# A change to a kernel

A Trainium2 kernel in raw Bass. Each change is traced through the code before it is run; then its result is given, and at the end why.

## The inputs

From the reference program:

~~~python
kernel_name = 'mk_macaron_d1_jaxref_r8_19df3a'
~~~

The reference program's inputs, by name, type and shape:

~~~text
L0_attn_x: float32 [2, 1024, 256]
L0_attn_Wq: float32 [256, 256]
L0_attn_Wk: float32 [256, 256]
L0_attn_Wv: float32 [256, 256]
L0_attn_Wo: float32 [256, 256]
L0_attn_Wg1: float32 [256, 16]
L0_attn_Wg2: float32 [16, 256]
L0_attn_norm_weight: float32 [256]
L0_ffn_gate_weight: float32 [32, 256]
L0_ffn_w1: float32 [32, 128, 256]
L0_ffn_w2: float32 [32, 256, 128]
L0_ffn_w3: float32 [32, 128, 256]
L0_ffn_sw1: float32 [256, 256]
L0_ffn_sw2: float32 [256, 256]
L0_ffn_sw3: float32 [256, 256]
~~~

## The kernel

This version passes the check below. Parts that the changes do not touch are left out, as marked.

~~~python
import numpy as np
import concourse.bass as bass
from concourse import mybir
from contextlib import ExitStack
F32 = mybir.dt.float32
F16 = mybir.dt.float16
I32 = mybir.dt.int32
ALU = mybir.AluOpType
ACT = mybir.ActivationFunctionType
AX = mybir.AxisListType
P = 128
B, N, H = 2, 1024, 256
T = B * N
NT = T // P
KC = H // P
E, I = 32, 128
NG, TOPG, TOPK = 8, 3, 6
EG = E // NG
# ... lines 19 to 22 left out
ST = (T * TOPG + NG * (P - 1)) // P
# ... lines 24 to 41 left out
def wait(eng, sem, value):
    if not (isinstance(value, int) and value <= 0):
        eng.wait_ge(sem, value)
# ... lines 45 to 49 left out
class Chain:
# ... lines 51 to 56 left out
    def loop(self, turns, steps, body, start=0):
        before = self.n
        with self.eng.Fori(start, start + turns) as it:
# ... lines 60 to 63 left out
def program(nc, x_in, w13_in, w2_in, gate_in, sw13_in, sw2_in, wqkv_in, wg2_in, wo_in, nw_in,
            const_in, out, table, y_table):
    ctx = ExitStack()
    with ctx:
# ... lines 68 to 71 left out
        bank = [ctx.enter_context(nc.psum_tensor(f"bank{i}", [P, 512], F32)) for i in range(8)]
        x = sb("x", [P, NT * H])
        weights = sb("weights", [P, NG * WG + E * H])
        w13, w2 = weights[:, 0:NG * WG].bitcast(F16), weights[:, NG * WG:]
        h_scale = sb("h_scale", [P, 1], I32)
# ... lines 77 to 97 left out
        ch, chp = Chain(nc.vector, sem("s_ch")), Chain(nc.gpsimd, sem("s_chp"))
        s_x = [sem(f"s_x{q}") for q in range(4)]
        s_raw = [sem(f"s_raw{q}") for q in range(NG // 2)]
# ... lines 101 to 112 left out
        def load_w13(sp):
            for g in range(NG):
                sp.dma_start(raw13(g), w13_in[:, g * WG:(g + 1) * WG]).then_inc(s_raw[g // 2], 16)
        def load_w2(sp, split):
            for g in range(NG - SHIFT, NG):
                at = (g + SHIFT - NG) * WG
# ... lines 119 to 124 left out
        def inverse_root(chp, out, value, width, eps, ready):
            chp(nc.gpsimd.tensor_tensor(out[:, 0:width], value, eps, ALU.add))
            nc.gpsimd.tensor_tensor(out[:, 0:width], out[:, 0:width], half[:, 0:width], ALU.pow).then_inc(ready, 1)
        def normalise(out, i, mv, rs):
            return nc.vector.tensor_scalar(out, x[:, bass.ds(i * H, H)], mv[:, 0:1], rs[:, 0:1],
                                           ALU.subtract, ALU.mult)
        def ffn(f, then):
            with ExitStack() as mem:
# ... lines 133 to 136 left out
                slots = sb("slots", [P, ST], I32)
                combine = sb("combine", [P, NT * TOPG], I32)
                group = sb("group", [P, ST], I32)
# ... lines 140 to 142 left out
        def route(f, sem, slots, combine, group):
            with ExitStack() as mem:
# ... lines 145 to 153 left out
                s_sq, s_sum, s_scale, s_up, s_hi, s_lo, s_lov = (
                    (sem(n) for n in ("s_sq", "s_sum", "s_scale", "s_up", "s_hi", "s_lo", "s_lov")) if f == 0
                    else [None] * 7)
                squares, total = sb("squares", [P, NG]), sb("total", [P, 1])
                exponent, w_scale = sb("exponent", [P, 1], I32), sb("w_scale", [P, 1], I32)
                s_d, s_e, s_wt, s_wst = sem("s_d"), sem("s_e"), sem("s_wt"), sem("s_wst")
                s_gm, s_pos, s_oh, s_idx = sem("s_gm"), sem("s_pos"), sem("s_oh"), sem("s_idx")
                s_ones, s_h, s_hc, s_g, s_y, s_yc, s_xa = (
                    sem(n) for n in ("s_ones", "s_h", "s_hc", "s_g", "s_y", "s_yc", "s_xa"))
                E16, G16, W3 = NT * E, NT * NG, NT * TOPG
                sc, msk, t1, t2, wts, ones = (sb(n, [P, E16]) for n in ("sc", "msk", "t1", "t2", "wts", "ones"))
                top, red, red2 = sb("top", [P, NT * 8]), sb("red", [P, NT]), sb("red2", [P, NT])
                gm, gs, slot = (sb(n, [P, G16]) for n in ("gm", "gs", "slot"))
                gm16, before16 = sb("gm16", [P, G16], F16), sb("before16", [P, P], F16)
                ones16, iota16 = sb("ones16", [P, P], F16), sb("iota16", [P, P], F16)
                start, end = sb("start", [P, NG]), sb("end", [P, NG])
                inti, intj = sb("inti", [P, W3], I32), sb("intj", [P, W3], I32)
                lo, hi, slot3 = (sb(n, [P, W3]) for n in ("lo", "hi", "slot3"))
                oh = [sb(f"oh{u}", [P, TOPG * (P + ST)], F16) for u in range(2)]
                cmp = sb("cmp", [P, ST * NG])
                s1, s3, gT = (sb(n, [P, KS * TB]) for n in ("s1", "s3", "gT"))
                ys = [sb(f"ys{u}", [P, H]) for u in range(2)]
                bT, bL, bPos, bIdx, bH = bank[0], bank[1], bank[2], bank[3], bank[4:8]
                bTs = (bank[0], bank[2])
                def v3(ap, k):
                    return ap.rearrange("p (t k) -> p t k", k=k)
                def wide(ap, k):
                    return ap.unsqueeze(2).broadcast_to([P, ap.shape[1], k])
                with nc.Block() as block:
                    @block.sync
                    def _(sp):
                        if f == 0:
                            load_all(sp)
                        for u in range(R):
                            sp.sem_inc(s_st[u], 16)
                        with sp.Fori(0, NT // R) as it:
                            for u in range(R):
                                wait(sp, s_xn, it * R + u + 1)
                                sp.dma_start(table[bass.ds((it * R + u) * P, P), 0:H], xn[u][:, :]
                                             ).then_inc(s_st[u], 16)
                        if f == 0:
                            load_w13(sp)
                            load_w2(sp, s_lov)
                        wait(sp, s_wt, 1)
                        sp.dma_start(table.rearrange("(t p) r -> p t r", p=P)[:, :, H:ROW], v3(wts[:, :], E)
                                     ).then_inc(s_wst, 16)
                        for u in range(R):
                            wait(sp, s_st[u], NT // R * 16 + 16)
                        wait(sp, s_wst, 16)
                    @block.gpsimd
                    def _(pool):
                        if f == 0:
                            nc.gpsimd.memset(half[:, :], -0.5)
                            nc.gpsimd.memset(eps_ln[:, :], LN_EPS)
                            chp(nc.gpsimd.memset(eps_rms[:, :], RMS_EPS))
                        def rstd(i, u):
                            wait(pool, s_var, i + 1)
                            inverse_root(chp, rs[u], mv[u][:, 1:2], 1, eps_ln[:, :], s_rstd)
                        def keep(i, u):
                            hold(pool, s_xt, i + 3, s_held)
                            nc.gpsimd.tensor_copy(
                                xnT[:, :].rearrange("p (c t) -> p c t", c=KC)[:, :, bass.ds(i * P, P)],
                                xt[u][:, :].rearrange("p (c t) -> p c t", c=KC)).then_inc(s_xnT, 1)
                        rstd(0, 0)
                        rstd(1, 1)
                        def body(it):
                            for u in range(R):
                                rstd(it * R + u + 2, (u + 2) % R)
                                keep(it * R + u, u)
                        chp.loop(NT // R - 1, R, body)
                        for u in range(R):
                            if u + 2 < R:
                                rstd(NT - R + u + 2, u + 2)
                            keep(NT - R + u, u)
                        def low(g):
                            wait(pool, s_hi, g + 1)
                            up, down = half13(g, 0), half13(g, 1)
                            nc.gpsimd.tensor_tensor(w13[:, down:down + WG], raw13(g), w13[:, up:up + WG], ALU.subtract
                                                    ).then_inc(s_lo, 1)
                        for it in range(T // TB):
                            if f == 0:
                                low(it)
                            wait(pool, s_hc, it + 1)
                            wait(pool, s_y, it * 4)
                            nc.gpsimd.tensor_tensor(gT[:, :], s1[:, :], s3[:, :], ALU.mult).then_inc(s_g, 1)
                            for u in range(4):
                                i = it * 4 + u
                                wait(pool, s_yc, i + 1)
                                nc.gpsimd.tensor_tensor(x[:, i * H:(i + 1) * H], x[:, i * H:(i + 1) * H],
                                                        ys[u % 2][:, :], ALU.add).then_inc(s_xa, 1)
                    @block.scalar
                    def _(act):
                        act.sem_inc(s_xt, 2)
                        with act.Fori(0, NT // R) as it:
                            for u in range(R):
                                i = it * R + u
                                wait(act, s_tr, i + 1 + R)
                                wait(act, s_lg, i + 1)
                                wait(act, s_xnT, i + 1)
                                nc.scalar.copy(xt[u][:, :], bTs[u % 2][:, 0:H]).then_inc(s_xt, 1)
                        wait(act, s_d, 1)
                        nc.scalar.activation(sc[:, :], t1[:, :], ACT.Exp).then_inc(s_e, 1)
                        def evacuate(it):
                            wait(act, s_h, it + 1)
                            wait(act, s_g, it)
                            for k in range(KS):
                                nc.scalar.activation(s1[:, k * TB:(k + 1) * TB], bH[k][:, :], ACT.Silu)
                            for k in range(KS):
                                last = nc.scalar.copy(s3[:, k * TB:(k + 1) * TB], bH[KS + k][:, :])
                            last.then_inc(s_hc, 1)
                        def outputs(it):
                            for u in range(4):
                                i = it * 4 + u
                                wait(act, s_y, i + 1)
                                wait(act, s_xa, i - 1)
                                nc.scalar.mul(ys[u % 2][:, :], bT[:, 0:H], 0.5).then_inc(s_yc, 1)
                        def square(g):
                            wait(act, s_raw[g // 2], 32)
                            nc.scalar.activation(w13[:, g * WG:(g + 1) * WG], raw13(g), ACT.Square,
                                                 accum_out=squares[:, g:g + 1]).then_inc(s_sq, 1)
                        def high(g):
                            wait(act, s_scale, 1)
                            wait(act, s_lo, g - SHIFT + 1)
                            scale = w_scale[:, :].bitcast(F32)
                            if g < SHIFT:
                                nc.scalar.activation(raw13(g), raw13(g), ACT.Copy, scale=scale).then_inc(s_up, 1)
                                wait(act, s_up, g + 1)
                                scale = 1.0
                            nc.scalar.activation(w13[:, half13(g, 0):half13(g, 0) + WG], raw13(g), ACT.Copy,
                                                 scale=scale).then_inc(s_hi, 1)
                        if f == 0:
                            for g in range(NG):
                                square(g)
                        for it in range(T // TB):
                            evacuate(it)
                            if it:
                                outputs(it - 1)
                            if f == 0:
                                high(2 * it)
                                high(2 * it + 1)
                        outputs(T // TB - 1)
                    @block.vector
                    def _(dve):
                        dve.sem_inc(s_xnT, R)
                        def stats(i, u, q):
                            if f == 0 and u == 0:
                                wait(dve, s_x[q], 16)
                            statistics(dve, ch, i, st[u], mv[u], s_var)
                        def norm(i, u, q):
                            wait(dve, s_tr, i + 1)
                            wait(dve, s_st[u], q * 16 + 16)
                            wait(dve, s_rstd, i + 1)
                            normalise(xn[u][:, :], i, mv[u], rs[u]).then_inc(s_xn, 1)
                        stats(0, 0, 0)
                        stats(1, 1, 0)
                        if f == 0:
                            for q in range(1, NT // R):
                                wait(dve, s_x[q], 16)
                        def body(it):
                            for u in range(R):
                                statistics(dve, ch, it * R + u + 2, st[(u + 2) % R], mv[(u + 2) % R], s_var)
                                norm(it * R + u, u, it)
                        ch.loop(NT // R - 1, R, body)
                        for u in range(R):
                            if u + 2 < R:
                                statistics(dve, ch, NT - R + u + 2, st[u + 2], mv[u + 2], s_var)
                            norm(NT - R + u, u, NT // R - 1)
                        wait(dve, s_c, 32)
                        nc.vector.tensor_copy(before16[:, :], c("before"))
                        nc.vector.tensor_copy(iota16[:, :], c("iota"))
                        nc.vector.memset(ones16[:, :], 1.0)
                        nc.vector.memset(ones[:, :], 1.0).then_inc(s_ones, 1)
                        wait(dve, s_ones, 1)
                        wait(dve, s_lg, NT + R)
                        lg = v3(bL[:, 0:E16], E)
                        ch(nc.vector.tensor_reduce(red[:, :], lg, AX.X, ALU.max))
                        nc.vector.tensor_tensor(v3(t1[:, :], E), lg, wide(red[:, :], E), ALU.subtract
                                                ).then_inc(s_d, 1)
                        wait(dve, s_e, 1)
# ... lines 333 to 338 stand in the diff
                                last = nc.vector.max(top[:, 8 * i:8 * i + 8], val[:, n * i:n * (i + 1)])
                            ch(last)
                            kth = v3(top[:, :], 8)[:, :, k - 1:k].broadcast_to([P, NT, n])
                            ch(nc.vector.tensor_tensor(m, v, kth, ALU.is_gt))
                            ch(nc.vector.tensor_tensor(v3(a, n), v, kth, ALU.is_equal))
                            ch(nc.vector.tensor_reduce(red[:, :], m, AX.X, ALU.add))
                            ch(nc.vector.tensor_tensor_scan(b, ones[:, 0:NT * n], a, 0.0, ALU.mult, ALU.add))
                            ch(nc.vector.tensor_reduce(red2[:, :], v3(a, n), AX.X, ALU.add))
                            ch(nc.vector.tensor_tensor(red2[:, :], v3(b, n)[:, :, n - 1], red2[:, :], ALU.subtract))
                            ch(nc.vector.tensor_tensor(red2[:, :], red2[:, :], red[:, :], ALU.subtract))
                            ch(nc.vector.tensor_scalar(red2[:, :], red2[:, :], float(k), None, ALU.add))
                            ch(nc.vector.tensor_tensor(v3(b, n), v3(b, n), wide(red2[:, :], n), ALU.is_le))
                            ch(nc.vector.tensor_tensor(a, a, b, ALU.mult))
                            ch(nc.vector.tensor_tensor(mask, mask, a, ALU.add))
# ... lines 353 to 367 stand in the diff
                        ch(nc.vector.tensor_scalar(inti[:, 0:NG], inti[:, 0:NG], 7, None, ALU.arith_shift_right))
                        ch(nc.vector.tensor_copy(start[:, :], inti[:, 0:NG]))
                        ch(nc.vector.tensor_tensor_scan(end[:, :], ones[:, 0:NG], start[:, :], 0.0, ALU.mult, ALU.add))
                        ch(nc.vector.tensor_tensor(start[:, :], end[:, :], start[:, :], ALU.subtract))
                        ch(nc.vector.tensor_scalar(start[:, :], start[:, :], float(P), None, ALU.mult))
                        ch(nc.vector.tensor_tensor(v3(slot[:, :], NG), v3(bPos[:, 0:G16], NG),
                                                   start[:, :].unsqueeze(1).broadcast_to([P, NT, NG]), ALU.add))
                        ch(nc.vector.tensor_tensor_scan(t1[:, 0:G16], ones[:, 0:G16], gm[:, :], 0.0, ALU.mult, ALU.add))
                        ch(nc.vector.tensor_tensor(v3(t1[:, 0:G16], NG), v3(t1[:, 0:G16], NG),
                                                   wide(c("rank0"), NG), ALU.subtract))
                        for k in range(TOPG):
                            ch(nc.vector.scalar_tensor_tensor(t2[:, 0:G16], t1[:, 0:G16], float(k), gm[:, :],
                                                              ALU.is_equal, ALU.mult))
                            ch(nc.vector.tensor_tensor(t2[:, 0:G16], t2[:, 0:G16], slot[:, :], ALU.mult))
                            ch(nc.vector.tensor_reduce(v3(slot3[:, :], TOPG)[:, :, k], v3(t2[:, 0:G16], NG),
                                                       AX.X, ALU.add))
                        ch(nc.vector.tensor_copy(combine[:, :], slot3[:, :]))
                        ch(nc.vector.tensor_scalar(inti[:, :], combine[:, :], P - 1, None, ALU.bitwise_and))
                        ch(nc.vector.tensor_scalar(intj[:, :], combine[:, :], 7, None, ALU.arith_shift_right))
# ... lines 387 to 393 stand in the diff
                                    col = it * (2 * TOPG) + (u * TOPG + k)
                                    nc.vector.tensor_scalar(oh[u][:, k * P:(k + 1) * P], iota16[:, :],
                                                            lo[:, bass.ds(col, 1)], None, ALU.is_equal)
                                    last = nc.vector.tensor_scalar(
                                        oh[u][:, TOPG * P + k * ST:TOPG * P + (k + 1) * ST], iota16[:, 0:ST],
# ... lines 399 to 404 stand in the diff
                                up, down = half13(g, 0), half13(g, 1)
                                nc.vector.scalar_tensor_tensor(
                                    w13[:, down:down + WG], raw13(g), w_scale[:, :].bitcast(F32), w13[:, up:up + WG],
                                    ALU.mult, ALU.subtract).then_inc(s_lov, 1)
                        cm = cmp[:, :].rearrange("p (s g) -> p s g", g=NG)
                        ch(nc.vector.tensor_tensor(cm, c("iota", 0, ST).unsqueeze(2).broadcast_to([P, ST, NG]),
                                                   end[:, :].unsqueeze(1).broadcast_to([P, ST, NG]), ALU.is_ge))
                        ch(nc.vector.tensor_reduce(t1[:, 0:ST], cm, AX.X, ALU.add))
                        ch(nc.vector.tensor_scalar(t1[:, 0:ST], t1[:, 0:ST], float(NG - 1), None, ALU.min))
                        ch(nc.vector.tensor_copy(group[:, :], t1[:, 0:ST]))
                        ch(nc.vector.tensor_tensor(v3(sc[:, :], EG), v3(sc[:, :], EG), wide(gm[:, :], EG), ALU.mult))
                        choose(msk[:, :], sc[:, :], E, TOPK)
                        ch(nc.vector.tensor_tensor(wts[:, :], sc[:, :], msk[:, :], ALU.mult))
                        ch(nc.vector.tensor_reduce(red[:, :], v3(wts[:, :], E), AX.X, ALU.add))
                        ch(nc.vector.tensor_scalar(red[:, :], red[:, :], 1e-20, None, ALU.add))
                        ch(nc.vector.reciprocal(red[:, :], red[:, :]))
                        ch(nc.vector.tensor_scalar(red[:, :], red[:, :], 0.5, h_scale[:, :].bitcast(F32),
                                                   ALU.mult, ALU.mult))
                        nc.vector.tensor_tensor(v3(wts[:, :], E), v3(wts[:, :], E), wide(red[:, :], E),
                                                ALU.mult).then_inc(s_wt, 1)
                        wait(dve, s_idx, NT + 2)
                        ch(nc.vector.tensor_copy(slots[:, :], bIdx[:, 0:ST]))
                    @block.tensor
                    def _(pe):
                        pe.sem_inc(s_tr, R)
                        pe.sem_inc(s_lg, R)
                        pe.sem_inc(s_idx, 2)
                        wait(pe, s_c, 32)
                        def transpose_tile(i, u):
                            wait(pe, s_xn, i + 1)
                            wait(pe, s_xt, i + 1)
                            for k in range(KC):
                                last = nc.tensor.transpose(bTs[u % 2][:, k * P:(k + 1) * P],
                                                           xn[u][:, k * P:(k + 1) * P], ident)
                            last.then_inc(s_tr, 1)
                        def logits(i, u):
                            wait(pe, s_xt, i + 3)
                            for k in range(KC):
                                last = nc.tensor.matmul(bL[:, bass.ds(i * E, E)], xt[u][:, k * P:(k + 1) * P],
                                                        gate[:, k * E:(k + 1) * E],
                                                        start=(k == 0), stop=(k == KC - 1))
                            last.then_inc(s_lg, 1)
                        transpose_tile(0, 0)
                        with pe.Fori(0, NT // R - 1) as it:
                            for u in range(R):
                                transpose_tile(it * R + (u + 1), (u + 1) % R)
                                logits(it * R + u, u)
                        for u in range(R):
                            if u < R - 1:
                                transpose_tile(NT - R + u + 1, u + 1)
                            logits(NT - R + u, u)
                        def shared_in(it, m):
                            if it == 0 and m == 0:
                                wait(pe, s_xnT, NT + R)
                                wait(pe, s_small, N_SMALL * 16)
                            wait(pe, s_hc, it)
                            for k in range(KC):
                                last = nc.tensor.matmul(
                                    bH[m][:, :], sw13[:, k * 2 * SI + m * P:k * 2 * SI + (m + 1) * P],
                                    xnT[:, k * T + it * TB:k * T + (it + 1) * TB],
                                    start=(k == 0), stop=(k == KC - 1))
                            if m == 2 * KS - 1:
                                last.then_inc(s_h, 1)
                        def shared_out(it, u):
                            wait(pe, s_g, it + 1)
                            wait(pe, s_yc, it * 4 + u)
                            for k in range(KS):
                                last = nc.tensor.matmul(bT[:, 0:H], gT[:, k * TB + u * P:k * TB + (u + 1) * P],
                                                        sw2[:, k * H:(k + 1) * H],
                                                        start=(k == 0), stop=(k == KS - 1))
                            last.then_inc(s_y, 1)
                        def ranks():
                            wait(pe, s_gm, 1)
                            nc.tensor.matmul(bPos[:, 0:G16], before16[:, :], gm16[:, :],
                                             start=True, stop=False, skip_group_check=True)
                            for j in range(NT):
                                cols = gm16[:, j * NG:(j + 1) * NG]
                                if j < NT - 1:
                                    nc.tensor.matmul(v3(bPos[:, (j + 1) * NG:G16], NG), ones16[:, :],
                                                     cols.unsqueeze(1).broadcast_to([P, NT - 1 - j, NG]),
                                                     start=False, stop=False, skip_group_check=True)
                                last = nc.tensor.matmul(bPos[:, G16:G16 + NG], ones16[:, :], cols,
                                                        start=False, stop=(j == NT - 1), skip_group_check=True)
                            last.then_inc(s_pos, 1)
                        def tokens_of_slots(i):
                            wait(pe, s_oh, i + 1)
                            for k in range(TOPG):
                                last = nc.tensor.matmul(
                                    bIdx[:, 0:ST], oh[i % 2][:, k * P:(k + 1) * P],
                                    oh[i % 2][:, TOPG * P + k * ST:TOPG * P + (k + 1) * ST],
                                    start=(i == 0 and k == 0), stop=(i == NT - 1 and k == TOPG - 1))
                            last.then_inc(s_idx, 1)
                        pieces = [(shared_in, 0, m) for m in range(4)]
                        for it in range(1, T // TB):
                            pieces += [(shared_in, it, m) for m in range(4)]
                            pieces += [(shared_out, it - 1, u) for u in range(4)]
                        pieces += [(shared_out, T // TB - 1, u) for u in range(4)]
                        def some(n):
                            for piece, it, part in pieces[:n]:
# ... lines 504 to 517 stand in the diff
        def experts(f, sem, slots, group):
            with ExitStack() as mem:
                def sb(name, shape, dt=F32):
                    return mem.enter_context(nc.sbuf_tensor(f"{name}_{f}", shape, dt))
                rows = [sb(f"rows{u}", [P, ROW]) for u in range(R)]
                window = [sb(f"window{u}", [P, R], I32) for u in range(2)]
                xh, xl = ([sb(f"{n}{u}", [P, H], F16) for u in range(2)] for n in ("exh", "exl"))
                s1 = [sb(f"es{u}", [P, EG * I]) for u in range(2)]
                g = [sb(f"eg{u}", [P, EG * I]) for u in range(2)]
                gT = [sb(f"egT{u}", [P, EG * I]) for u in range(2)]
                y = [sb(f"ey{u}", [P, H]) for u in range(R)]
                s_win = sem("s_win")
                s_rows = [sem(f"s_rows{u}") for u in range(R)]
                s_free = sem("s_free")
                s_xp, s_xh, s_xt, s_h, s_s, s_g, s_gp, s_gt, s_yp, s_y = (
                    sem(n) for n in ("e_xp", "e_xh", "e_xt", "e_h", "e_s", "e_g", "e_gp", "e_gt", "e_yp", "e_y"))
                s_yst = [sem(f"s_yst{u}") for u in range(R)]
                bX, bG, bY = bank[0], bank[1], bank[2]
                bH1, bH3 = bank[4:6], bank[6:8]
                with nc.Block() as block:
                    @block.gpsimd
                    def _(pool):
                        with pool.Fori(0, ST // (2 * R)) as it:
                            for w in range(2):
                                nc.gpsimd.tensor_copy(window[w][:, :], slots[:, bass.ds(it * 2 * R + w * R, R)]
                                                      ).then_inc(s_win, 1)
                                wait(pool, s_win, it * 2 + w + 1)
                                for u in range(R):
                                    hold(pool, s_free, it * 2 * R + w * R + u + 1, s_held)
                                    pool.indirect_dma_start(
                                        out=rows[u][:, :], out_offset=None, in_=table,
                                        in_offset=bass.IndirectOffsetOnAxis(ap=window[w][:, u:u + 1], axis=0)
                                    ).then_inc(s_rows[u], 16)
                    @block.tensor
                    def _(pe):
                        def weights(t):
                            return pe.value_load(group[0:1, bass.ds(t, 1)], min_val=0, max_val=NG - 1)
                        def transpose_in(t, u, q):
                            wait(pe, s_rows[u], (q + 1) * 16)
                            wait(pe, s_xt, t + 1)
                            for k in range(KC):
                                last = nc.tensor.transpose(bX[:, k * P:(k + 1) * P],
                                                           rows[u][:, k * P:(k + 1) * P], ident)
                            last.then_inc(s_xp, 1)
                        def up(t, u):
                            gr = weights(t)
                            wait(pe, s_xt, t + 2)
                            wait(pe, s_g, t + 1)
                            for m, b in enumerate((bH1[u % 2], bH3[u % 2])):
                                for k in range(KC):
                                    for x16, part in ((xh, 0), (xh, 1), (xl, 0)):
                                        last = nc.tensor.matmul(
                                            b[:, :], x16[u % 2][:, k * P:(k + 1) * P],
                                            w13[:, bass.ds(gr * (2 * WG) + (part * WG + (k * 2 + m) * EG * I), EG * I)],
                                            start=(k == 0 and x16 is xh and part == 0),
                                            stop=(k == KC - 1 and x16 is xl))
                            last.then_inc(s_h, 1)
                        def transpose_mid(t, u):
                            wait(pe, s_g, t + 3)
                            wait(pe, s_gt, t + 1)
                            for k in range(EG):
                                last = nc.tensor.transpose(bG[:, k * I:(k + 1) * I],
                                                           g[u % 2][:, k * I:(k + 1) * I], ident)
                            last.then_inc(s_gp, 1)
                        def down(t, u):
                            gr = weights(t)
                            wait(pe, s_gt, t + 2)
                            wait(pe, s_y, t + 1)
                            for k in range(EG):
                                last = nc.tensor.matmul(bY[:, 0:H], gT[u % 2][:, k * I:(k + 1) * I],
                                                        w2[:, bass.ds(gr * EG * H + k * H, H)],
                                                        start=(k == 0), stop=(k == EG - 1))
                            last.then_inc(s_yp, 1)
                        def step(t, u, q, mid=True, out=True, ahead=True):
# ... lines 592 to 602 left out
                        with pe.Fori(1, ST // R - 1) as it:
# ... lines 604 to 611 left out
                    def _(act):
# ... lines 613 to 617 left out
                        def step(t, u, yq, out=True, tile=True, ahead=True):
                            if tile and ahead:
                                copy_in(t + 1, u + 1)
                            if tile:
                                wait(act, s_h, t + 1)
                                wait(act, s_g, t + 1)
                                nc.scalar.activation(s1[u % 2][:, :], bH1[u % 2][:, :], ACT.Silu,
                                                     scale=h_scale[:, :].bitcast(F32)).then_inc(s_s, 1)
# ... lines 626 to 632 left out
                        with act.Fori(1, ST // R - 1) as it:
# ... lines 634 to 640 left out
                    def _(dve):
# ... lines 642 to 645 left out
                        def low_in(t, u):
                            wait(dve, s_xh, t + 1)
                            wait(dve, s_h, t - 1)
                            nc.vector.scalar_tensor_tensor(xl[u % 2][:, :], bX[:, 0:H], X_SCALE, xh[u % 2][:, :],
                                                           ALU.mult, ALU.subtract).then_inc(s_xt, 1)
                        def product(t, u):
                            gr = dve.value_load(group[0:1, bass.ds(t, 1)], min_val=0, max_val=NG - 1)
                            wait(dve, s_s, t + 1)
                            wait(dve, s_gp, t - 1)
                            for k in range(EG):
                                last = nc.vector.scalar_tensor_tensor(
                                    g[u % 2][:, k * I:(k + 1) * I], s1[u % 2][:, k * I:(k + 1) * I],
                                    rows[u][:, bass.ds(gr * EG + (H + k), 1)], bH3[u % 2][:, k * I:(k + 1) * I],
                                    ALU.mult, ALU.mult)
# ... lines 660 to 675 left out
                        with dve.Fori(1, ST // R - 1) as it:
# ... lines 677 to 682 left out
                    def _(sp):
                        for u in range(R):
                            sp.sem_inc(s_yst[u], 16)
                        with sp.Fori(0, ST // R) as it:
# ... lines 687 to 692 left out
        def gather_back(combine):
# ... lines 694 to 696 left out
            with ExitStack() as mem:
                rows = [mem.enter_context(nc.sbuf_tensor(f"back{u}_{f}", [P, H], F32)) for u in range(2 * TOPG)]
                window = [mem.enter_context(nc.sbuf_tensor(f"bwin{u}_{f}", [P, TOPG], I32)) for u in range(2)]
                s_win, s_add, s_out = sem("b_win"), sem("b_add"), sem("s_out")
                s_rows = [sem(f"b_rows{u}") for u in range(2)]
                with nc.Block() as block:
                    @block.gpsimd
                    def _(pool):
                        with pool.Fori(0, NT // 2) as it:
# ... lines 706 to 716 left out
                    def _(dve):
                        dve.sem_inc(s_add, 2)
                        def body(it):
                            for u in range(2):
                                xs = x[:, bass.ds((it * 2 + u) * H, H)]
                                wait(dve, s_rows[u], (it + 1) * TOPG * 16)
                                for k in range(TOPG):
                                    ch(nc.vector.tensor_tensor(xs, xs, rows[u * TOPG + k][:, :], ALU.add))
# ... lines 725 to 727 left out
                    def _(sp):
                        with sp.Fori(0, NT) as i:
# ... lines 730 to 732 left out
        def attention(combine):
            with ExitStack() as mem:
# ... lines 735 to 740 left out
                st, mv, rstd, window = pair("st", 6), pair("mv", 2), pair("rstd", 1), [
                    mem.enter_context(nc.sbuf_tensor(f"awin{b}", [P, TOPG], I32)) for b in range(B)]
# ... lines 743 to 749 left out
                s_win, s_add = sem("win"), sem("add")
# ... lines 751 to 770 left out
                with nc.Block() as block:
                    @block.tensor
                    def _(pe):
                        def loop(first, end, body):
                            with pe.Fori(first, end) as n:
# ... lines 776 to 866 left out
                    def _(act):
                        def loop(first, end, body):
                            with act.Fori(first, end) as n:
# ... lines 870 to 912 left out
                    def _(pool):
# ... lines 914 to 928 left out
                        def swapped(n, b, j):
                            wait(pool, qk_ok, j + 3)
                            hold(pool, rot_ok, j + 1, s_held)
                            for a in range(2):
                                o, i = a * HD // 2, (1 - a) * HD // 2
                                s = const[:, bass.ds(n * HD + (CONST["sin"][0] + o), HD // 2)]
                                last = nc.gpsimd.tensor_tensor(
                                    heads(swap[b][:, :])[:, :, o:o + HD // 2], heads(qk[b][:, :])[:, :, i:i + HD // 2],
                                    s.unsqueeze(1).broadcast_to([P, 2 * HEADS, HD // 2]), ALU.mult)
                            last.then_inc(swap_ok, 1)
                        def decayed_k(n, b, j):
                            wait(pool, rot_ok, j + 3)
                            wait(pool, o_ok, j + 1)
                            nc.gpsimd.tensor_tensor(heads(kd[b][:, :]), heads(rot[b][:, H:2 * H]),
                                                    c("decay_k").unsqueeze(2).broadcast_to([P, HEADS, HD]), ALU.mult
                                                    ).then_inc(kd_ok, 1)
                        def decayed_q(n, b, j):
                            wait(pool, qt_ok, j + 2)
                            wait(pool, o_ok, j + 1)
                            nc.gpsimd.tensor_tensor(qd[b][:, :], qT[b][:, :], c("decay_q"), ALU.mult).then_inc(qd_ok, 1)
# ... lines 949 to 954 left out
                    def _(dve):
# ... lines 956 to 960 left out
                        def add_rows(n, b, j):
# ... lines 962 to 964 left out
                            for k in range(TOPG):
                                ch(nc.vector.tensor_tensor(xs, xs, back[k][b][:, :], ALU.add))
# ... lines 967 to 972 left out
                        def silu(n, b, j):
                            wait(dve, sig_ok, j + 2)
                            wait(dve, swap_ok, j + 1)
                            nc.vector.tensor_tensor(qk[b][:, :], sig[:, :], bQK[:, :], ALU.mult).then_inc(qk_ok, 1)
                        def cosine(n, b, j):
# ... lines 978 to 981 left out
                            nc.vector.tensor_tensor(heads(rot[b][:, :]), heads(qk[b][:, :]),
                                                    cos.unsqueeze(1).broadcast_to([P, 2 * HEADS, HD]), ALU.mult
                                                    ).then_inc(cos_ok, 1)
                        def rotate(n, b, j):
                            wait(dve, cos_ok, j + 1)
                            wait(dve, swap_ok, j + 3)
                            nc.vector.tensor_tensor(rot[b][:, :], rot[b][:, :], swap[b][:, :], ALU.add).then_inc(rot_ok, 1)
                        def decay_scores(p):
                            def stage(n, b, j):
# ... lines 991 to 994 left out
                                nc.vector.tensor_tensor(score[b][:, r * 4 * P:(r + 1) * 4 * P], bS[p % 2][:, :],
                                                        c("decay", r * 4 * P, (r + 1) * 4 * P), ALU.mult
                                                        ).then_inc(sm_ok, 1)
                            return stage
                        def gated(n, b, j):
                            wait(dve, o_ok, j + 3)
                            wait(dve, sg_ok, j + 2)
                            nc.vector.tensor_tensor(outer[:, :].rearrange("p (k c) -> p k c", k=KC),
                                                    bO[:, 0:H].rearrange("p (k c) -> p k c", k=KC),
                                                    c("block").unsqueeze(1).broadcast_to([P, KC, P]), ALU.mult)
                            ch(nc.vector.tensor_tensor(xg[b][:, :], xg[b][:, :], bO[:, H:2 * H], ALU.mult))
                            for k in range(KC):
                                s = state[b][:, k * P:(k + 1) * P]
                                nc.vector.scalar_tensor_tensor(s, s, c("decay_c", k, k + 1), outer[:, k * P:(k + 1) * P],
                                                               ALU.mult, ALU.add).then_inc(ch.sem, 1)
                            ch.n, ch.k = ch.n + KC, ch.k + KC
                            wait(dve, ch.sem, ch.n)
                            ch(nc.vector.scalar_tensor_tensor(outer[:, :], xg[b][:, :], 1.0 / HD, xg[b][:, :],
                                                              ALU.mult, ALU.mult))
                            dve.sem_inc(u_ok, 1)
                            nc.vector.tensor_reduce(ms[b][:, :], heads(outer[:, :]), AX.X, ALU.add).then_inc(ms_ok, 1)
                        def scale_heads(n, b, j):
                            wait(dve, rs_ok, j + 1)
                            nc.vector.tensor_tensor(heads(xg[b][:, :]), heads(xg[b][:, :]),
                                                    rs[b][:, :].unsqueeze(2).broadcast_to([P, HEADS, HD]), ALU.mult
                                                    ).then_inc(xg_ok, 1)
                        def add(n, b, j):
                            wait(dve, wo_ok, j + 3)
                            xs = x[:, bass.ds((n + b * CH) * H, H)]
                            nc.vector.tensor_tensor(xs, xs, bGate[:, 0:H], ALU.add).then_inc(xa_ok, 1)
                        mask = [decay_scores(p) for p in range(4)]
                        run([(norm, 1), (mask[0], -1), (mask[1], -1), (silu, 0), (scale_heads, -2), (cosine, 0),
                             (mask[2], -1), (mask[3], -1), (rotate, 0), (add_rows, 2), (gated, -1), (add, -2)],
# ... lines 1028 to 1057 left out
def kernel(**inputs):
# ... lines 1059 to 1063 left out
    w13 = np.stack([a["w1"], a["w3"]]).reshape(2, NG, EG, I, KC, P).transpose(5, 1, 4, 0, 2, 3)
# ... lines 1065 to 1086 left out
~~~

## The check

Each version is built for the chip and then run in the instruction-level simulator with its race detector on. The run must end, and the outputs must be finite and agree with the reference within bounds. A version can fail by a data race, a semaphore race, a deadlock, NaN or inf, wrong values, a read of memory that it has not written, or a refusal by the build. The simulator fills memory that was never written with NaN and refuses most reads of bytes that still belong to an earlier tile.

## Change 1, to the kernel above

~~~diff
--- before.py
+++ after.py
@@ -333,6 +333,15 @@
                         ch(nc.vector.tensor_reduce(red[:, :], v3(sc[:, :], E), AX.X, ALU.add))
                         ch(nc.vector.reciprocal(red[:, :], red[:, :]))
                         ch(nc.vector.tensor_tensor(v3(sc[:, :], E), v3(sc[:, :], E), wide(red[:, :], E), ALU.mult))
+                        def scales():
+                            wait(dve, s_sum, 1)
+                            ch(nc.vector.tensor_reduce(total[:, :], bPos[:, 0:NG], AX.X, ALU.add))
+                            ch(nc.vector.tensor_scalar(exponent[:, :], total[:, :].bitcast(I32), 24, None,
+                                                       ALU.arith_shift_right))
+                            nc.vector.tensor_scalar(w_scale[:, :], exponent[:, :], -2.0 ** 23, 204 * 2.0 ** 23,
+                                                    ALU.mult, ALU.add).then_inc(s_scale, 1)
+                            ch(nc.vector.tensor_scalar(h_scale[:, :], exponent[:, :], 2.0 ** 23, 39 * 2.0 ** 23,
+                                                       ALU.mult, ALU.add))
                         def choose(mask, val, n, k):
                             v, m, a, b = v3(val, n), v3(mask, n), t1[:, 0:NT * n], t2[:, 0:NT * n]
                             for i in range(NT):
@@ -353,15 +362,6 @@
                         ch(nc.vector.tensor_reduce(gs[:, :], v3(sc[:, :], EG), AX.X, ALU.max))
                         choose(gm[:, :], gs[:, :], NG, TOPG)
                         nc.vector.tensor_copy(gm16[:, :], gm[:, :]).then_inc(s_gm, 1)
-                        if f == 0:
-                            wait(dve, s_sum, 1)
-                            ch(nc.vector.tensor_reduce(total[:, :], bIdx[:, 0:NG], AX.X, ALU.add))
-                            ch(nc.vector.tensor_scalar(exponent[:, :], total[:, :].bitcast(I32), 24, None,
-                                                       ALU.arith_shift_right))
-                            nc.vector.tensor_scalar(w_scale[:, :], exponent[:, :], -2.0 ** 23, 204 * 2.0 ** 23,
-                                                    ALU.mult, ALU.add).then_inc(s_scale, 1)
-                            ch(nc.vector.tensor_scalar(h_scale[:, :], exponent[:, :], 2.0 ** 23, 39 * 2.0 ** 23,
-                                                       ALU.mult, ALU.add))
                         wait(dve, s_pos, 1)
                         ch(nc.vector.tensor_scalar(start[:, :], bPos[:, G16:G16 + NG], float(P - 1), None, ALU.add))
                         ch(nc.vector.tensor_copy(inti[:, 0:NG], start[:, :]))
@@ -387,7 +387,7 @@
                         ch(nc.vector.tensor_copy(lo[:, :], inti[:, :]))
                         ch(nc.vector.tensor_copy(hi[:, :], intj[:, :]))
                         token0 = CONST["token"][0]
-                        with dve.Fori(0, NT // 2) as it:
+                        def ones_of(it):
                             for u in range(2):
                                 wait(dve, s_idx, it * 2 + u + 1)
                                 for k in range(TOPG):
@@ -399,6 +399,12 @@
                                         hi[:, bass.ds(col, 1)], const[:, bass.ds(it * 2 + (token0 + u), 1)],
                                         ALU.is_equal, ALU.mult)
                                 last.then_inc(s_oh, 1)
+                        with dve.Fori(0, NT // 4) as it:
+                            ones_of(it)
+                        if f == 0:
+                            scales()
+                        with dve.Fori(NT // 4, NT // 2) as it:
+                            ones_of(it)
                         if f == 0:
                             for g in range(SHIFT, NG):
                                 wait(dve, s_hi, g + 1)
@@ -504,14 +510,13 @@
                                 piece(it, part)
                             del pieces[:n]
                         some(4)
-                        if f == 0:
-                            wait(pe, s_sq, NG)
-                            wait(pe, s_ones, 1)
-                            nc.tensor.matmul(bIdx[:, 0:NG], ones[:, 0:P], squares[:, :], start=True, stop=True
-                                             ).then_inc(s_sum, 1)
                         ranks()
                         some(6)
                         for i in range(NT):
+                            if f == 0 and i == NT // 2:
+                                wait(pe, s_sq, NG)
+                                nc.tensor.matmul(bPos[:, 0:NG], ones[:, 0:P], squares[:, :], start=True, stop=True
+                                                 ).then_inc(s_sum, 1)
                             tokens_of_slots(i)
                             some(1)
                         some(len(pieces))
~~~

### Trace

1. The hunks, in order.
 - DVE, after the softmax: the scale code becomes `def scales()`. Its reduce now reads `bPos[:, 0:NG]` (bank[2]) instead of `bIdx[:, 0:NG]` (bank[3]). It touches `total`, `exponent`, `w_scale`, `h_scale`, `s_sum`, `s_scale`.
 - DVE, after `gm16`: the inline `if f == 0` copy is removed, with its `wait(dve, s_sum, 1)`.
 - DVE: the `Fori(0, NT // 2)` body becomes `ones_of(it)`, touching `oh`, `s_idx`, `s_oh`.
 - DVE: that loop is split into `Fori(0, NT // 4)`, `scales()` and `Fori(NT // 4, NT // 2)`.
 - PE: the block before `ranks()` is removed (`wait(pe, s_sq, NG)`, `wait(pe, s_ones, 1)` and the squares matmul into bIdx). The matmul goes into the token loop at `i == NT // 2`, writes `bPos[:, 0:NG]` and increments `s_sum`.

2. Constants: T = 2048 and NT = 16, so `NT // 4` = 4, `NT // 2` = 8, NG = 8, G16 = 128. `T // TB` follows from four 128-token outputs per block (`i = it * 4 + u` covers 16 tiles), so it is 4.

3. Does the new matmul overwrite ranks before DVE reads them? `slot` and `start` read bPos through `ch(...)`, which comes before any `ones_of`. PE reaches i = 8 after `tokens_of_slots(7)`, whose `wait(pe, s_oh, i + 1)` asks for 8. DVE makes those increments after both reads. The wait on `s_oh` closes the data hazard.

4. Does `start=True` spoil an open group? By the Trainium skill's PSUM page, `first_mm` clears the bits of the whole bank over the written quadrants. The ranks group ended with `stop=(j == NT - 1)` and its values are already consumed. The open token group is in bIdx, bank[3], so clearing bits in bank[2] leaves it alone. The old form used bIdx before that group opened; the new one could not have, so the bank choice is sound. Columns 0 to 7 are written before the reduce reads columns 0 to 7, ordered by `s_sum`.

5. The dropped `wait(pe, s_ones, 1)`: who orders `ones` against the matmul? DVE executes `wait(dve, s_ones, 1)` before routing, and PE's later `wait(pe, s_gm, 1)` follows a DVE increment behind that wait. `squares` is still covered by `wait(pe, s_sq, NG)`. Closed.

6. DVE loops: the first covers it = 0..3, tokens 0..7. Its largest wait is `wait(dve, s_idx, it * 2 + u + 1)` = 3*2+1+1 = 8. PE starts `s_idx` with 2, so six token groups (0..5) suffice. The second loop starts at it = 4 with wait 9, and its last is 16, met by 14 groups. At it = 4 the column is 4*6 + u*3 + k = 24 for u = k = 0, continuing from 23. Between the loops DVE waits `s_sum`, needing PE past tokens 0..7, which need `s_oh` 8; the first loop supplies exactly 8. Seen between DVE and PE token groups alone, this closes.

7. What else stands before i = 8 on PE? The list `pieces` begins with `shared_in(0, 0..3)`, then for it = 1 `shared_in(1, 0..3)` and `shared_out(0, 0..3)`. `some(4)` takes the first four. Then come `ranks()` and `some(6)`: `shared_in(1, 0..3)`, `shared_out(0, 0)`, `shared_out(0, 1)`. All of these precede the token loop on PE.

8. `shared_in(1, 0)` has `wait(pe, s_hc, it)` = 1. ACT makes that at the end of `evacuate(0)`, which needs `s_h` 1 from `shared_in(0, 3)` and `s_g` 0. That is reachable: before it ACT runs only the eight `square(g)` calls, which wait on raw loads.

9. `shared_out(0, 0)` has `wait(pe, s_g, it + 1)` = 1. The only increment of `s_g` is on Pool, on the `gT` product. For f == 0 Pool first runs `low(it)`, that is `low(0)`, which has `wait(pool, s_hi, g + 1)` = 1.

10. `s_hi` is incremented by `high(g)` on ACT. `high(0)` begins with `wait(act, s_scale, 1)`. It stands right after `evacuate(0)`, since `if it:` skips outputs at it = 0. ACT therefore stops at `s_scale` = 0 until DVE supplies it.

11. `s_scale` is incremented in `scales()` only, after `wait(dve, s_sum, 1)`. Its place is now after the first `ones_of` loop. Where does `s_sum` come from? Only from the squares matmul at i = 8 on PE, behind `some(6)`.

12. The ring, by values. PE sits in `shared_out(0, 0)` with `s_g` = 0, needing 1. Pool sits in `low(0)` with `s_hi` = 0, needing 1. ACT sits in `high(0)` with `s_scale` = 0, needing 1. DVE needs `s_sum` = 1 from PE, which is behind the stopped piece. Each engine's waits stand in its own program order, so PE cannot reach the matmul first.

13. Where exactly does DVE stop? It passes `s_pos` because `ranks()` ran before `some(6)`. In `ones_of(0)` it waits 1 and 2, both met by the starting 2. In `ones_of(1)`, u = 0, it waits `s_idx` 3, which needs `tokens_of_slots(0)`. PE has not reached that. So DVE stops even before `scales()`, with `s_oh` = 2. This corrects step 6: that count holds only if PE gets past `some(6)`.

14. Is there an escape? `shared_out(0, 1)` would add a second ring: `wait(pe, s_yc, it * 4 + u)` = 1 needs `outputs(0)`, which on ACT follows `high(0)`, `high(1)` and `evacuate(1)`. In the earlier form the squares matmul stood before `ranks()` and `some(6)`, and DVE's `scales` code stood right after `s_gm`, so `s_scale` needed no shared output. With f == 1 the block is skipped, but f == 0 is where `s_sum` and `s_scale` are real semaphores, and `load_all` belongs to it.

15. Remaining places: `h_scale` is written before `red` uses it on DVE, and DVE's `wait(dve, s_hi, g + 1)` loop still follows `scales()`. No new operand is illegal: PE writes fp32 to PSUM within one bank, and DVE reads one PSUM input. No earlier race appears on the way to the stop.

16. Weighing: bank reuse and accumulation bits close through `s_oh` and the finished ranks group. The ring PE `s_g` → Pool `s_hi` → ACT `s_scale` → DVE `s_sum`/`s_idx` → PE closes on every schedule in the first feed-forward. The forecast is a hang with all four compute engines waiting.

Verdict before the run: it deadlocks (chance of passing: 2 in 100).

### Result

The version deadlocked.

~~~text
DeadlockException: Deadlock detected!
simulate(): machine quiescent with 24 timeline(s) still parked — deadlock:
  core 0 I-1116: parked on SemWait { wait: SyncWait { sync_type: semaphore, id: 143, ant_name: Some("s_g_0"), wait_mode: sem_ge_imm, wait_value: Some(1), wait_reg: None }, receive_overhead_ns: 29 }
  core 0 I-127: parked on SemWait { wait: SyncWait { sync_type: semaphore, id: 131, ant_name: Some("s_lov_0"), wait_mode: sem_ge_imm, wait_value: Some(1), wait_reg: None }, receive_overhead_ns: 0 }
  core 0 I-251: parked on SemWait { wait: SyncWait { sync_type: semaphore, id: 129, ant_name: Some("s_hi_0"), wait_mode: sem_ge_imm, wait_value: Some(1), wait_reg: None }, receive_overhead_ns: 35 }
[cut]
~~~

## Trying a fix

Step 12 found the ring. `s_g_0` at 1 is PE's `shared_out(0, 0)` in `some(6)`; `s_hi_0` at 1 is Pool's `low(0)`; SP's `s_lov_0` at 1 trails them. A repair must keep every `shared_out` behind the squares matmul at `i == NT // 2`; repacing the pieces preserves its place.

~~~diff
--- before.py
+++ after.py
@@ -512,5 +512,5 @@
                         some(4)
                         ranks()
-                        some(6)
+                        some(4 if f == 0 else 6)
                         for i in range(NT):
                             if f == 0 and i == NT // 2:
@@ -519,5 +519,6 @@
                                                  ).then_inc(s_sum, 1)
                             tokens_of_slots(i)
-                            some(1)
+                            if f != 0 or i >= NT // 2:
+                                some(1)
                         some(len(pieces))
         def experts(f, sem, slots, group):
~~~

Before i = 8 PE now issues only `shared_in(0, *)` and `shared_in(1, *)`, which need `s_hc` 1 at most. Tokens 0 to 7 then feed DVE's first loop, the matmul raises `s_sum`, and `scales()` frees ACT, Pool and the outputs. Remaining pieces need nothing from the later DVE code. The bPos overwrite stays behind `s_oh` 8. The risk is a race the hang hid, or a wait in left-out lines around SHIFT; both look unlikely. Chance of passing: 88 in 100.

The patched version passed the check.

The pass confirms the ring and its cure; the patched version was not run on a chip. "A repair must" is too strong: a repair could instead take both `low` off Pool's path and `high` off ACT's path to the shared outputs issued before i = 8. Moving `low` alone would leave the second ring of step 14. "`s_hc` 1 at most" omits `s_xnT` and `s_small`. The SHIFT remark rested on left-out lines. The patch gives up the interleaving of pieces with tokens 0 to 7 at f == 0: ten pieces no longer precede i = 8. The hunks were not tested separately.

## Why change 1 failed

The rule is in the code: each engine blocks on its own waits in order, so a result moved behind a wait cannot feed that wait. In the original kernel the matmul stood before `ranks()` and `some(6)`, and the scale code directly after `gm16`, so no shared output was needed first. A chip would hang too (not run).

The trace in hindsight. The forecast was right. Steps 7, 9 to 11 and 13 decided it. Step 8 is false in "before it ACT runs only the eight `square(g)` calls": ACT also runs the 16 `xt` copies and the `Exp` behind `wait(act, s_d, 1)` first; these complete before `s_gm`, so the ring stands. Step 12 has "DVE needs `s_sum` = 1 from PE": DVE is parked earlier, at `s_idx` 3, as step 13 shows. The second ring of step 14, through `s_yc` 1, is real in the failing code. In the patched version `outputs(0)` still follows `high(0)` and `high(1)`, but `shared_out(0, 1)` now comes after the squares matmul. Its pass with the same bPos matmul agrees with steps 3 to 5 in the simulator.

To carry over. When a producer is moved later in one engine's program, list every wait that engine meets before the new place and follow each through the other engines back to the moved result; here a piece taken from `pieces` by `some(6)` needed it through Pool, ACT and DVE.
